# A change to a kernel

A Trainium2 kernel in raw Bass. Each change is traced through the code before it is run; then its result is given, and at the end why.

## The inputs

From the reference program:

~~~python
kernel_name = 'mk_gnn_resnorm_d2_gnn_r8_c708e9'
~~~

The reference program's inputs, by name, type and shape:

~~~text
x: float32 [12500, 128]
src: int32 [200000]
dst: int32 [200000]
edge_attr3_1x32: float32 [200000, 1, 32]
edge_type_5: int32 [200000]
edge_weight1: float32 [200000, 1]
L0_gnn_w1: float32 [640, 128]
L0_gnn_b1: float32 [640]
L0_gnn_g1: float32 [128]
L0_gnn_be1: float32 [128]
L0_gnn_w2: float32 [640, 128]
L0_gnn_b2: float32 [640]
L0_gnn_g2: float32 [128]
L0_gnn_be2: float32 [128]
L1_gnn_W_in: float32 [128, 128]
L1_gnn_Wf1: float32 [32, 128]
L1_gnn_bf1: float32 [128]
L1_gnn_Wf2: float32 [128, 128]
L1_gnn_bf2: float32 [128]
L1_gnn_Wo1: float32 [128, 128]
L1_gnn_bo1: float32 [128]
L1_gnn_Wo2: float32 [128, 128]
L1_gnn_bo2: float32 [128]
~~~

## The kernel

This version passes the check below. Parts that the changes do not touch are left out, as marked.

~~~python
import numpy as np
import concourse.bass as bass
from concourse import mybir
from contextlib import ExitStack
N, E, D, T, RBF = 12500, 200000, 128, 5, 32
EPS = 1e-5
P = 128
TD = T * D
WINDOW = 128
GROUP_TILES = 4
GROUP_EDGES = GROUP_TILES * P
HALF_TILES = 2 * GROUP_TILES
ITER_TILES = 2 * HALF_TILES
COLS_HALF = HALF_TILES * P
ITERS = -(-E // (ITER_TILES * P))
HALVES = 2 * ITERS + 2
TILES = ITERS * ITER_TILES
GATHER_SLOTS = 4
PAIRS = ITERS // 2
MSG_SLOTS = 4
MSG_COLS = 16 * 512
COLS = TILES + GATHER_SLOTS * HALF_TILES
GROUPS = TILES // GROUP_TILES
RANGE_PARTS = GROUPS // GROUP_TILES
BLOCKS = -(-N // P)
NPAD = BLOCKS * P
WIDE = 512
WIDE_STEPS = -(-N // WIDE)
CHUNKS = -(-NPAD // WIDE)
NBUF = CHUNKS * WIDE
X_PARTS = 5
X_COLS = N // X_PARTS
BN_CHUNK = 500
SLOTS = 6
OUT_SLOTS = 8
TRANS_ITERS = BLOCKS // SLOTS
LOOP4Y = (CHUNKS - 1) // 4
LOOP8Y = (CHUNKS - 1) // OUT_SLOTS
STORE_LAG = 5
POOL_CHUNKS = CHUNKS - 3
HIGH = BLOCKS
HOT = GROUP_TILES * HIGH
ROW = D + 16
STEP_SLOTS = 8
HOT_SLOTS = 4
FIRST_ITERS = 56
GROUPS_IN = [FIRST_ITERS * GROUP_TILES, GROUPS - FIRST_ITERS * GROUP_TILES]
STEPS_IN = [g + BLOCKS - 1 for g in GROUPS_IN]
BESIDE = ITERS - FIRST_ITERS - 1
CHUNKS_IN = CHUNKS - 1
CHUNK_ITERS = ITERS - CHUNKS_IN
FIRST_STEPS = BESIDE * STEP_SLOTS
STEPS = FIRST_STEPS + STEPS_IN[1]
STEP_LOOPS = (STEPS_IN[1] - 2) // STEP_SLOTS
STEP_COLS = STEPS + 7
FAR = 1.0e6
EXP_LN_SET = 6
assert ITERS % 2 == 0 and FIRST_ITERS % 2 == 0 and CHUNK_ITERS % 2 == 0
assert X_COLS * X_PARTS == N and X_COLS % BN_CHUNK == 0 and GROUPS % 4 == 0
assert FIRST_STEPS >= STEPS_IN[0] and FIRST_STEPS <= WIDE and HOT <= WIDE and 4 * LOOP4Y == OUT_SLOTS * LOOP8Y == CHUNKS - 1
def gnn_program(nc, dram, out):
    f32, bf16, i32, i16 = mybir.dt.float32, mybir.dt.bfloat16, mybir.dt.int32, mybir.dt.int16
    ALU, ACT, AX = mybir.AluOpType, mybir.ActivationFunctionType, mybir.AxisListType
    ds = bass.ds
    ctx = ExitStack()
    with ctx:
        def sb(name, shape, dt=f32):
            return ctx.enter_context(nc.sbuf_tensor(name, shape, dt))
        def pb(name, shape):
            return ctx.enter_context(nc.psum_tensor(name, shape, f32))
        def sem(name):
            return ctx.enter_context(nc.semaphore(name))
        table = [nc.dram_tensor(f"messages_{i}", (NPAD, TD), f32).ap() for i in range(2)]
        htable = nc.dram_tensor("h_in", (NBUF, D), f32).ap()
        x1_rows = nc.dram_tensor("x1_rows", (CHUNKS * P, WIDE), f32).ap()
        sorted_rows = nc.dram_tensor("sorted_rows", (TILES * P, ROW), f32).ap()
        dst_rows = nc.dram_tensor("dst_rows", (RANGE_PARTS + 1, 4 * GROUP_EDGES), i16).ap()
        base_dram = nc.dram_tensor("group_base", (RANGE_PARTS, 4), i32).ap()
        span_dram = nc.dram_tensor("group_span", (RANGE_PARTS, 4), i32).ap()
        buf_x = sb("buf_x", [P, NBUF])
        buf_a = sb("buf_a", [P, NBUF])
        src_idx = sb("src_idx", [P, COLS], i32)
        msg_idx = sb("msg_idx", [P, COLS], i32)
        dst_local = sb("dst_local", [P, COLS])
        cutoff = sb("cutoff", [P, COLS])
        base_row = sb("base_row", [1, GROUPS + 4], i32)
        base_bc = sb("base_bc", [P, GROUPS], i32)
        span_bc = sb("span_bc", [P, GROUPS], i32)
        flag_f = sb("flag_f", [P, 1])
        flag_i = sb("flag_i", [P, 1], i32)
        idx_stage = sb("idx_stage", [P, GATHER_SLOTS, HALF_TILES], i32)
        edge_rows = sb("edge_rows", [P, 2 * HALF_TILES * ROW])
        onehot = sb("onehot", [P, 2, HALF_TILES, WINDOW])
        work = sb("work", [P, 10 * WIDE])
        x_onehot = sb("x_onehot", [P, GROUP_TILES, WIDE])
        x_rem = sb("x_rem", [P, GROUP_TILES])
        h_stage = sb("h_stage", [P, 2, P])
        ones_d = sb("ones_d", [P, P])
        iota_f = sb("iota_f", [P, WIDE])
        part_i = sb("part_i", [P, 1], i32)
        part_f = sb("part_f", [P, 1])
        w_types = [sb(f"w_types_{i}", [P, TD]) for i in range(2)]
        b_types = [sb(f"b_types_{i}", [P, TD]) for i in range(2)]
        gamma = [sb(f"gamma_{i}", [P, 1]) for i in range(2)]
        beta = [sb(f"beta_{i}", [P, 1]) for i in range(2)]
        w_in = sb("w_in", [P, D])
        ident = sb("ident", [P, P])
        wf1 = sb("wf1", [RBF + 1, D])
        wf2 = sb("wf2", [P, D])
        biases = sb("biases", [1, 2, D])
        bias_rest = sb("bias_rest", [1, 2, 2, D])
        bias_parts = sb("bias_parts", [1, 3, 2, D], bf16)
        bias_rows = sb("bias_rows", [3, 2, D], bf16)
        ones_rows = sb("ones_rows", [3, P], bf16)
        filter_bias = sb("filter_bias", [P, D])
        biased = sb("biased", [P, WIDE])
        cut_stage = sb("cut_stage", [P, 2, HALF_TILES])
        wo1 = sb("wo1", [P, D])
        bo1 = sb("bo1", [P, 1])
        wo2 = sb("wo2", [P, D])
        src_high = sb("src_high", [P, COLS], bf16)
        earlier = sb("earlier", [P, P], bf16)
        ones_b = sb("ones_b", [P, P], bf16)
        first_place = sb("first_place", [P, 2, HOT])
        block_end = sb("block_end", [P, 2])
        block_end_i = sb("block_end_i", [P, 1], i32)
        beyond_blocks = sb("beyond_blocks", [P, 1])
        bn_mv = sb("bn_mv", [P, 2])
        bn_scale = sb("bn_scale", [P, 1])
        bn_shift = sb("bn_shift", [P, 1])
        bn_tmp = sb("bn_tmp", [P, 2])
        eps_col = sb("eps_col", [P, 1])
        zero_col = sb("zero_col", [P, 1])
        half_col = sb("half_col", [P, 1])
        bn_cols = [first_place[:, 0, 0:N // BN_CHUNK * 6], work[:, 0:N // BN_CHUNK * 6]]
        bn_raw = [c.rearrange("p (c s) -> p c s", s=6) for c in bn_cols]
        ln_cols = msg_idx[:, 0:OUT_SLOTS * 40].bitcast(f32)
        ln_raw = ln_cols[:, 0:OUT_SLOTS * 24].rearrange("p (c s) -> p c s", s=6)
        ln_mv = ln_cols[:, OUT_SLOTS * 24:OUT_SLOTS * 32].rearrange("p (c s) -> p c s", s=2)
        ln_log, ln_rstd = (ln_cols[:, OUT_SLOTS * (32 + 4 * i):OUT_SLOTS * (36 + 4 * i)] for i in range(2))
        half_cols = HALF_TILES * D
        gathered = [[c.rearrange("p (t n) -> p t n", t=HALF_TILES) for c in (
            edge_rows[:, 0:half_cols], edge_rows[:, half_cols:2 * half_cols],
            spare[:, at:at + half_cols], spare[:, at + half_cols:at + 2 * half_cols])]
            for spare, at in ((buf_x, 0), (buf_a, 3 * WIDE))]
        msg_halves = [c[:, h * HALF_TILES * ROW:(h + 1) * HALF_TILES * ROW].rearrange("p (t n) -> p t n", t=HALF_TILES)
                      for c in (edge_rows, buf_a[:, MSG_COLS:MSG_COLS + 2 * HALF_TILES * ROW]) for h in range(2)]
        out_rows = work[:, 0:SLOTS * TD].rearrange("p (q n) -> p q n", q=SLOTS)
        stage5 = work[:, :].rearrange("p (a j n) -> p a j n", a=5, j=2)
        abs_z, relu_z, log_z, soft = (stage5[:, a] for a in range(4))
        soft_halves = [stage5[:, 3], stage5[:, 2]]
        high_hot = work[:, SLOTS * TD:SLOTS * TD + 2 * HOT].bitcast(bf16).rearrange("p (h j n) -> p h j n", h=2, j=2)
        picked = work[:, 3 * WIDE:3 * WIDE + 2 * HOT].rearrange("p (j n) -> p j n", j=2)
        lanes = work[:, 3 * WIDE + 2 * HOT:3 * WIDE + 4 * HOT].rearrange("p (j n) -> p j n", j=2)
        lane_counts = first_place[:, 1, :].bitcast(bf16).rearrange("p (i n) -> p i n", i=2)
        place_stage = work[:, SLOTS * TD + 3 * HOT:SLOTS * TD + 3 * HOT + 2 * HALF_TILES].rearrange("p (h t) -> p h t", h=2)
        x1_stage = buf_a[:, 2 * WIDE:3 * WIDE]
        rows_in = buf_a[:, 2 * WIDE:2 * WIDE + STEP_SLOTS * GROUP_TILES * ROW].rearrange("p (q t n) -> p q t n", q=STEP_SLOTS, t=GROUP_TILES)
        x_in, squares, centred = (work[:, i * WIDE:(i + 1) * WIDE] for i in range(3))
        square_sum, sd, rstd = (buf_a[:, 10432 + 8 * i:10436 + 8 * i] for i in range(3))
        h_rows = buf_a[:, 8 * WIDE:9 * WIDE]
        y_rows = [c[:, i * WIDE:(i + 1) * WIDE] for c in (edge_rows, onehot[:, :, :, :].rearrange("p h t n -> p (h t n)"))
                  for i in range(4)]
        dst_bc = buf_a[:, 0:COLS_HALF].bitcast(i16).rearrange("p (h n) -> p h n", h=2)
        h_edge = buf_a[:, 6144:7168].rearrange("p (j n) -> p j n", j=2)
        h_win = buf_a[:, 7168:7680].rearrange("p (h j n) -> p h j n", h=2, j=2)
        x_dst = buf_a[:, 7680:8192]
        x_h = buf_a[:, 5632:5632 + P]
        places = msg_idx
        f_sb = buf_a[0:RBF + 1, 10496:10496 + 4 * GROUP_EDGES].rearrange("p (h j n) -> p h j n", h=2, j=2)
        spread = onehot[:, :, :, :].rearrange("p h t n -> p h (t n)")
        step_hot = [work[:, i * WIDE:(i + 1) * WIDE].rearrange("p (t n) -> p t n", t=GROUP_TILES) for i in (2, 3, 8, 9)]
        window_at = dst_local[:, 0:STEP_COLS]
        step_group = dst_local[0:1, STEP_COLS:2 * STEP_COLS].bitcast(i32)
        step_column = src_high[0:1, 0:2 * STEP_COLS].bitcast(i32)
        x1_in = buf_a[:, 12 * WIDE:16 * WIDE].rearrange("p (q n) -> p q n", q=4)
        spare_hots = [x_onehot[:, 2 * i:2 * i + 2, :].rearrange("p a (t n) -> p (a t) n", n=WINDOW) for i in range(2)]
        hots = [onehot[:, 0], onehot[:, 1]] + spare_hots
        dst_groups = buf_a[0:RANGE_PARTS, 0:4 * GROUP_EDGES].bitcast(i32).rearrange("p (g n) -> p g n", g=4)
        dst_short = buf_a[0:RANGE_PARTS, 4 * GROUP_EDGES:6 * GROUP_EDGES].bitcast(i16)
        dst_tiles = onehot[:, :, :, :].rearrange("p h t n -> p (h t n)")[:, 0:COLS].bitcast(i32)
        src_split = onehot[:, :, :, :].rearrange("p h t n -> p (h t n)")[:, 0:COLS].bitcast(i32)
        type_tiles = edge_rows[:, 0:COLS].bitcast(i32)
        block_counts = [x_onehot[:, i, 0:HOT] for i in range(2)]
        block_ends, end_column = x_onehot[:, 2, 0:HOT], x_onehot[:, 3, 0:HIGH]
        step_reached = x_onehot[:, 3, HIGH:HIGH + (STEPS + 2) // 2].bitcast(bf16)
        iota_i = x_onehot[:, 0, :].bitcast(i32)
        range_f = x_onehot[0:RANGE_PARTS, 1, 0:8].rearrange("p (a g) -> p a g", a=2)
        range_i = x_onehot[0:RANGE_PARTS, 1, 8:16].bitcast(i32).rearrange("p (a g) -> p a g", a=2)
        off_f = x_onehot[0:RANGE_PARTS, 1, 16:24].rearrange("p (a g) -> p a g", a=2)
        limits = x_onehot[0:RANGE_PARTS, 1, 24:27]
        banks = pb("banks", [P, 8 * WIDE])
        ps_a = [banks[:, 2 * i * WIDE:2 * (i + 1) * WIDE] for i in range(3)]
        ps_b = [banks[:, (4 + i) * WIDE:(5 + i) * WIDE] for i in range(4)]
        ps_z = [ps_a[0][:, j * WIDE:(j + 1) * WIDE] for j in range(2)]
        ps_w = [ps_a[1][:, j * WIDE:(j + 1) * WIDE] for j in range(2)]
        ps_sums = [[bank[:, j * WINDOW:(j + 1) * WINDOW] for j in range(2)]
                   for bank in (ps_b[0], ps_b[1], ps_b[3], ps_a[0][:, WIDE:2 * WIDE])]
        ps_extra = ps_b[2]
        ps_counts = [ps_b[3][:, 0:HOT], ps_a[1][:, 0:HOT]]
        ps_before = [ps_a[0][:, WIDE:WIDE + HOT], ps_a[1][:, WIDE:WIDE + HOT]]
        ps_steps = [ps_b[2][:, 0:FIRST_STEPS], ps_b[3][:, 0:STEPS_IN[1]]]
        ps_seg = [ps_b[2][:, 0:P], ps_b[0][:, 0:P], ps_b[1][:, 0:P]]
        ps_h, ps_c = ps_b[0:2], ps_b[2:4]
        ps_mean, ps_hrows, ps_xrows = ps_w[0], ps_w[1], ps_b[2]
        ps_iota = ps_a[0][:, 0:WINDOW]
        ps_step_iota = ps_b[3][:, WIDE - P:WIDE]
        s_range_in, s_edges_in, s_const_in = sem("range_in"), sem("edges_in"), sem("const_in")
        s_x_in = [sem(f"x_in_{i}") for i in range(X_PARTS)]
        s_iota, s_setup = sem("iota_made"), sem("setup_step")
        s_short, s_short_out = sem("rows_shortened"), sem("short_rows_out")
        s_range_out, s_range_back = sem("range_stored"), sem("range_back")
        s_parts_in, s_bias_split = sem("bias_rows_in"), sem("bias_split")
        s_bn, s_bn_sd = [sem(f"bn_step_{i}") for i in range(2)], [sem(f"bn_sd_{i}") for i in range(2)]
        s_h_ready = [sem(f"h_ready_{i}") for i in range(2)]
        s_mm_done = [sem(f"transform_done_{i}") for i in range(2)]
        s_row_ready = [sem(f"rows_ready_{i}") for i in range(2)]
        s_row_out = [[sem(f"rows_out_{i}_{q}") for q in range(SLOTS)] for i in range(2)]
        s_clear = [sem(f"acc_cleared_{i}") for i in range(2)]
        s_idx = [sem(f"idx_ready_{i}") for i in range(3)]
        s_gather = [[sem(f"gathered_{h}_{j}") for j in range(2)] for h in range(GATHER_SLOTS)]
        s_onehot = [sem(f"onehot_ready_{i}") for i in range(2)]
        s_agg = [sem(f"agg_ready_{i}") for i in range(2)]
        s_acc = [sem(f"acc_done_{i}") for i in range(2)]
        s_xoh = [sem(f"extra_onehot_{i}") for i in range(3)]
        s_xagg = [sem(f"extra_agg_{i}") for i in range(3)]
        s_xt_in = sem("x_chunk_in")
        s_y, s_mean, s_yc, s_sq, s_sd, s_rsd = (sem(n) for n in (
            "y_done", "mean_ready", "centred", "squares_summed", "sd_done", "sd_inverted"))
        s_rows, s_x1, s_hrow = sem("rows_turned"), sem("x1_done"), sem("h_rows_ready")
# ... lines 231 to 258 left out
        SUMS = 8
        AHEAD = 3
        def scattered(uses):
            return uses * (16 * HALF_TILES)
        RANGE_LINKS = 11
        def turns(engine, first, end, rolled=False):
            if rolled:
                with engine.Fori(first, end) as r:
                    yield r
            else:
                yield from range(first, end)
# ... lines 270 to 288 left out
                def store_messages(n, q):
                    sp.wait_ge(s_row_ready[rnd], n + (1 + SLOT3))
                    sp.dma_start(table[rnd][ds(n * P, P), :], out_rows[:, q, :]).then_inc(s_row_out[rnd][q], 16)
# ... lines 292 to 300 left out
            def load_attributes(h, half):
                sp.dma_start(f_sb[0:RBF, h, :, :], dram["attr"][ds(half * (2 * RBF), 2 * RBF), :]
                             .rearrange("(j r) n -> r j n", j=2)).then_inc(s_f_in[h], 16)
            def load_ends(h, half):
                sp.dma_start(dst_bc[:, h, :], dst_flat[0:1, ds(half * COLS_HALF, COLS_HALF)].broadcast_to([P, COLS_HALF])
                             ).then_inc(s_edge_in[h], 16)
# ... lines 307 to 309 left out
            def load_x(m):
                sp.dma_start(x_in, dram["xT"][:, ds(m * WIDE, WIDE)]).then_inc(s_xt_in, 16)
            def store_chunk(m):
                sp.wait_ge(s_hrow, m + (1 + SLOT2))
                sp.dma_start(htable[ds(m * WIDE, WIDE), :].rearrange("(b p) n -> p b n", p=P),
                             h_rows.rearrange("p (b n) -> p b n", b=4)).then_inc(s_hout, 16)
                sp.wait_ge(s_x1, m + (1 + SLOT2))
                sp.dma_start(x1_rows[ds(m * P, P), :], x1_stage).then_inc(s_x1out, 16)
# ... lines 318 to 325 left out
            def load_windows(h, bases):
                for j in range(2):
                    sp.dma_start(h_win[:, h, j, :], htable[ds(bases[j], WINDOW), :]).then_inc(s_win_in[h], 16)
            def load_bases(r):
                return nc.values_load_multi_w_load_instructions(
                    base_row[0:1, ds(r * 4, 4)], engines=[mybir.EngineType.SP], min_val=0, max_val=N - WINDOW,
                    skip_runtime_bounds_check_because="computed as a minimum with N - WINDOW")[1]
            bases = load_bases(0)
            flag = nc.sync.value_load(flag_i[0:1, 0:1], min_val=0, max_val=1)
            def first_windows():
                for h in range(2):
                    load_windows(h, bases[2 * h:2 * h + 2])
            def last_chunk():
                store_chunk(CHUNKS_IN)
                sp.wait_ge(s_hout, 16 * CHUNKS + 16)
                sp.wait_ge(s_x1out, 16 * CHUNKS + 16)
            def load_steps(k, j, n, used):
                groups = nc.values_load_multi_w_load_instructions(
                    step_group[0:1, ds(k, 4)], engines=[mybir.EngineType.SP], min_val=0,
                    max_val=(GROUPS - 1) * GROUP_EDGES, skip_runtime_bounds_check_because="computed from the sorted places")[1]
                for i in range(n):
                    q = j + i
                    sp.wait_ge(s_seg, used + q)
                    sp.dma_start(rows_in[:, q, :, :].rearrange("p t n -> p (t n)"),
                                 sorted_rows[ds(groups[i], GROUP_EDGES), :].rearrange("(p t) n -> p (t n)", p=P)
                                 ).then_inc(s_step_in[q], 16)
# ... lines 352 to 396 left out
            def load_x1(m):
                sp.dma_start(x1_in[:, m % 4, :], x1_rows[m * P:(m + 1) * P, :]).then_inc(s_x1_in[m % 4], 16)
            def store_rows(m):
                sp.wait_ge(s_fin[m >= POOL_CHUNKS], m + 1 - POOL_CHUNKS * (m >= POOL_CHUNKS))
                sp.dma_start(out[m * WIDE:(m + 1) * WIDE, :].rearrange("(b p) n -> p b n", p=P),
                             y_rows[m % OUT_SLOTS].rearrange("p (b n) -> p b n", b=4)).then_inc(s_fin_out[m % OUT_SLOTS], 16)
# ... lines 403 to 472 left out
            def normalise(q):
                for b in range(4):
                    row, cols = q * 4 + b, y_rows[q][:, b * P:(b + 1) * P]
                    last = nc.gpsimd.tensor_scalar(cols, cols, ln_mv[:, row, 0:1], ln_rstd[:, row:row + 1],
                                                   ALU.subtract, ALU.mult)
                last.then_inc(s_fin[0], 1)
# ... lines 479 to 488 left out
        def _(act):
# ... lines 490 to 494 left out
                def normalised(n, j):
                    act.wait_ge(s_mm_done[rnd], n + 1)
                    nc.scalar.activation(h_stage[:, j % 2, :], feat[:, ds(n * P, P)], ACT.Relu,
                                         bias=bn_shift[:, 0:1], scale=bn_scale[:, 0:1]).then_inc(s_h_ready[rnd], 1)
# ... lines 499 to 556 left out
            def inverse_deviation(steps, q, chunks):
                act.wait_ge(s_ln_mv, steps * 4 + 4 * chunks)
                act.sem_inc(s_ln_turn, 1)
                rows = slice(q * 4, (q + chunks) * 4)
                nc.scalar.activation(ln_log[:, rows], ln_mv[:, rows, 1], ACT.Ln, bias=eps_col[:, 0:1]).then_inc(s_ln, 1)
                act.wait_ge(s_ln, steps + 1)
                act.sem_inc(s_ln_turn, 1)
                nc.scalar.activation(ln_rstd[:, rows], ln_log[:, rows], ACT.Exp, scale=-0.5).then_inc(s_ln, 1)
            def softplus_chunks(r, first):
                for j in range(OUT_SLOTS):
                    m = r * OUT_SLOTS + j
                    out_softplus(m, j % 2)
                    if j % 2 and not (first and j == 1):
                        inverse_deviation(m - 3, (j - 3) % OUT_SLOTS, 2)
            softplus_chunks(0, True)
# ... lines 572 to 577 left out
        def _(dve):
            chain_sem, chain_at = None, 0
            def begin_chain(s, at=0):
                nonlocal chain_sem, chain_at
                chain_sem, chain_at = s, at
            def link(ins):
                nonlocal chain_at
                chain_at += 1
                ins.then_inc(chain_sem, 1)
                dve.wait_ge(chain_sem, chain_at)
# ... lines 588 to 604 left out
            def set_up():
# ... lines 606 to 616 left out
                link(nc.vector.tensor_scalar(src_split, src_idx[:, :], 7, None, ALU.arith_shift_right))
                link(nc.vector.tensor_copy(src_high[:, :], src_split))
                full, rest = divmod(E, P)
                if rest:
# ... lines 621 to 630 left out
                link(nc.vector.memset(ones_rows[:, :], 1.0))
                link(nc.vector.memset(ones_b[:, :], 1.0))
                link(nc.vector.tensor_scalar(earlier[:, :], iota_f[:, 0:P], part_f[:, 0:1], None, ALU.is_gt))
                link(nc.vector.tensor_scalar(beyond_blocks[:, :], part_f[:, :], float(BLOCKS), float(2 * STEPS),
# ... lines 635 to 645 left out
            def node_stats(rnd, feat, c):
                nc.vector.bn_stats(bn_raw[rnd][:, ds(c, 1), :].rearrange("p o s -> p (o s)"),
                                   feat[:, ds(c * BN_CHUNK, BN_CHUNK)]).then_inc(s_bn[rnd], 1)
# ... lines 649 to 662 left out
                def add_bias(n, q, stored):
                    dve.wait_ge(s_mm_done[rnd], n + (1 + SLOT2))
                    dve.wait_ge(s_row_out[rnd][q], stored)
                    nc.vector.tensor_tensor(out_rows[:, q, :], ps_a[q % 3][:, 0:TD], b_types[rnd][:, :],
                                            ALU.add).then_inc(s_row_ready[rnd], 1)
# ... lines 668 to 672 left out
            def stage_indices(p, half, slot):
                rows = msg_idx if p < 2 else places
                nc.vector.tensor_copy(idx_stage[:, slot, :], rows[:, ds(half * HALF_TILES, HALF_TILES)]).then_inc(s_idx[p], 1)
            def build_onehot(p, half, slot):
                shape = [P, HALF_TILES, WINDOW]
                nc.vector.tensor_tensor(
                    hots[slot], ps_iota.unsqueeze(1).broadcast_to(shape),
                    dst_local[:, ds(half * HALF_TILES, HALF_TILES)].unsqueeze(2).broadcast_to(shape),
                    ALU.is_equal).then_inc(s_onehot[p], 1)
            def build_high(p, it, h):
                shape = [P, HALF_TILES, HIGH]
                nc.vector.tensor_tensor(
                    high_hot[:, h, :, :].rearrange("p j (t n) -> p (j t) n", t=GROUP_TILES),
                    ps_iota[:, 0:HIGH].unsqueeze(1).broadcast_to(shape),
                    src_high[:, ds(it * ITER_TILES + h * HALF_TILES, HALF_TILES)].unsqueeze(2).broadcast_to(shape),
                    ALU.is_equal).then_inc(s_hot[p], 1)
            def count_lanes(k, h, j, i):
                dve.wait_ge(s_hot[0], k + 1)
                dve.wait_ge(s_count, k * 2 + (j + 1))
                nc.vector.tensor_tensor(lane_counts[:, i, :], lane_counts[:, i, :], high_hot[:, h, j, :], ALU.add
                                        ).then_inc(s_count, 1)
            def load_lanes(i):
                if i:
                    dve.wait_ge(s_picked, 2 * FIRST_ITERS)
                nc.vector.tensor_copy(lanes[:, 0, :], first_place[:, i, :]).then_inc(s_passed, 1)
            def pair_lanes(k, h, i):
                dve.wait_ge(s_hot[1], k + 1)
                dve.wait_ge(s_passed, k + (i + 1))
                nc.vector.tensor_tensor(lanes[:, 1, :], lanes[:, 0, :], high_hot[:, h, 0, :], ALU.add).then_inc(s_paired, 1)
            def pick_places(k, h):
                dve.wait_ge(s_paired, k + 1)
                dve.wait_ge(s_placed, k + SLOT2)
                nc.vector.tensor_tensor(picked, lanes, high_hot[:, h, :, :], ALU.mult).then_inc(s_picked, 1)
            def pass_lanes(k, h):
                dve.wait_ge(s_picked, k + 1)
                nc.vector.tensor_tensor(lanes[:, 0, :], lanes[:, 1, :], high_hot[:, h, 1, :], ALU.add).then_inc(s_passed, 1)
            def add_places(k, h):
                dve.wait_ge(s_picked, k + 1)
                dve.wait_ge(s_placed_out, k + 1)
                nc.vector.tensor_reduce(place_stage[:, h, :].rearrange("p (j t) -> p j t", j=2),
                                        picked.rearrange("p j (t n) -> p j t n", t=GROUP_TILES), AX.X,
                                        ALU.add).then_inc(s_placed, 1)
            def keep_places(it, h, k):
                dve.wait_ge(s_placed, k + (1 + SLOT2))
                nc.vector.tensor_copy(places[:, ds(it * ITER_TILES + h * HALF_TILES, HALF_TILES)], place_stage[:, h, :]
                                      ).then_inc(s_placed_out, 1)
            def keep_counts():
                begin_chain(s_first)
                dve.wait_ge(s_closed, 2)
                for i in range(2):
                    link(nc.vector.tensor_copy(block_counts[i].rearrange("p (n t) -> p n t", t=GROUP_TILES),
                                               ps_counts[i].rearrange("p (t n) -> p n t", t=GROUP_TILES)))
                    link(nc.vector.tensor_copy(first_place[:, i, :], ps_before[i]))
# ... lines 726 to 747 left out
            def steps_reached():
                begin_chain(s_reached)
                for i in range(2):
                    n = (FIRST_STEPS, STEPS_IN[1])[i]
                    link(nc.vector.tensor_scalar(step_reached[:, i * FIRST_STEPS:i * FIRST_STEPS + n], iota_f[:, 0:n],
                                                 block_end[:, i:i + 1], None, ALU.is_ge))
# ... lines 754 to 768 left out
            def accumulate(p, acc, r, h, j, bases, slot):
                g = r * 4 + (2 * h + j)
                dve.wait_ge(s_agg[p], r * 2 + (h + 1))
                dve.wait_ge(s_acc[p], g + SUMS)
                at = acc[:, ds(bases[2 * h + j], WINDOW)]
                nc.vector.tensor_tensor(at, at, ps_sums[slot][j], ALU.add).then_inc(s_acc[p], 1)
            def beyond_window(p, acc, r, h):
                for j in range(2):
# ... lines 777 to 788 left out
                    with dve.Fori(0, WIDE_STEPS) as b:
# ... lines 790 to 798 left out
                        at = acc[:, ds(b * WIDE, WIDE)]
                        nc.vector.tensor_tensor(at, at, ps_extra[:, :], ALU.add)
                    nc.vector.drain()
            def load_bases(r):
                return nc.values_load_multi_w_load_instructions(
                    base_row[0:1, ds(r * 4, 4)], engines=[mybir.EngineType.DVE], min_val=0, max_val=N - WINDOW,
                    skip_runtime_bounds_check_because="computed as a minimum with N - WINDOW")[1]
            def y_chunk(m):
                dve.wait_ge(s_xt_in, m * 16 + 16)
                chunk = buf_x[:, ds(m * WIDE, WIDE)]
                nc.vector.scalar_tensor_tensor(out=chunk, in0=x_in, scalar=2.0, in1=chunk, op0=ALU.mult,
                                               op1=ALU.add).then_inc(s_y, 1)
            def centre(m):
                dve.wait_ge(s_mean, m + 1)
                dve.wait_ge(s_rows, m + SLOT2)
                nc.vector.tensor_tensor(centred, buf_x[:, ds(m * WIDE, WIDE)], ps_mean, ALU.subtract).then_inc(s_yc, 1)
# ... lines 815 to 852 left out
            def round_loop(p, acc, first, end, i, beyond):
                for r2 in turns(dve, first // 2, end // 2, beyond):
                    for u in range(2):
                        r = r2 * 2 + u
                        bases = load_bases(r)
                        for h in range(2):
                            round_half(p, acc, r, u, h, i, bases, beyond)
            def hots_ahead(p):
                for half in range(1, AHEAD):
                    build_onehot(p, half, half)
            def count_beyond():
                round_loop(0, buf_a, 0, FIRST_ITERS, 0, True)
                round_loop(0, buf_a, FIRST_ITERS, ITERS, 1, True)
                dve.wait_ge(s_acc[0], GROUPS + SUMS)
                with dve.Fori(0, CHUNKS_IN) as c:
                    node_stats(1, buf_a, c)
# ... lines 869 to 891 left out
            def chunk_step(r, u, first):
                m = r - CHUNK_ITERS
                bases = load_bases(r)
                if not first:
                    scale_rows(m - 1)
                dve.wait_ge(s_acc[1], r * 4 + SUMS)
# ... lines 898 to 946 left out
            def soft_half(k, h):
                for j in range(2):
                    dve.wait_ge(s_act, k * 6 + (6 + j))
                    nc.vector.scalar_tensor_tensor(out=soft_halves[h][:, j, :], in0=ps_z[j], scalar=0.0,
                                                   in1=abs_z[:, j, :], op0=ALU.max, op1=ALU.add).then_inc(s_soft, 1)
            def spread_half(it, h):
                dve.wait_ge(s_edge_in[h], it * 16 + 16)
                for j in range(2):
                    nc.vector.tensor_scalar(spread[:, h, j * WIDE:(j + 1) * WIDE], dst_bc[:, h, j * WIDE:(j + 1) * WIDE],
                                            part_f[:, 0:1], None, ALU.is_equal).then_inc(s_spread, 1)
            def stage_cutoff(it, h):
                nc.vector.tensor_copy(cut_stage[:, h, :],
                                      cutoff[:, ds(it * ITER_TILES + h * HALF_TILES, HALF_TILES)]).then_inc(s_cut, 1)
# ... lines 960 to 981 left out
                            tile = slice(t * D, (t + 1) * D)
                            at = h_edge[:, ds(j, 1), tile].rearrange("p o n -> p (o n)")
                            cut = cut_stage[:, h, ds(j * GROUP_TILES + t, 1)]
                            last = nc.vector.scalar_tensor_tensor(out=at, in0=ps_w[0][:, tile], scalar=cut, in1=at,
                                                                  op0=ALU.mult, op1=ALU.add)
                        last.then_inc(s_xadd, 1)
                    nc.vector.drain()
            def step_onehot(k, q, loaded):
                shape = [P, GROUP_TILES, P]
                dve.wait_ge(s_step_in[q], loaded)
                dve.wait_ge(s_seg, k + 1 + (STEP_SLOTS - HOT_SLOTS))
                nc.vector.scalar_tensor_tensor(
                    out=step_hot[q % HOT_SLOTS], in0=rows_in[:, q, :, D:D + 1].broadcast_to(shape),
                    scalar=window_at[:, ds(k, 1)], in1=ps_step_iota.unsqueeze(1).broadcast_to(shape),
                    op0=ALU.subtract, op1=ALU.is_equal).then_inc(s_step_hot, 1)
            def load_columns(k):
                return nc.values_load_multi_w_load_instructions(
                    step_column[0:1, ds(k, 4)], engines=[mybir.EngineType.DVE], min_val=0, max_val=NPAD - P,
                    skip_runtime_bounds_check_because="computed from the sorted places")[1]
            def add_segment(k, q, column, bank):
                dve.wait_ge(s_seg, k + (1 + STEP_SLOTS))
                dve.wait_ge(s_added, k + SLOT2)
                at = buf_x[:, ds(column, P)]
                nc.vector.tensor_tensor(at, at, ps_seg[bank], ALU.add).then_inc(s_added, 1)
            def convolution_step(r, u, uses, beyond, adding=False, last_turn=False):
                for h in range(2):
                    k = r * 2 + h
                    if adding:
                        turn = r - (FIRST_ITERS + 1)
                        columns = load_columns(turn * STEP_SLOTS + 4 * h)
                    def add_step(i):
                        q = 4 * h + i
                        n = turn * STEP_SLOTS + q
                        if not last_turn or q + 2 < STEP_SLOTS:
                            step_onehot(n + 2, (q + 2) % STEP_SLOTS, turn * 16 + 16 * ((q + 2) // STEP_SLOTS + 1))
                        add_segment(n, q, columns[i], 0)
                    spread_half(r + h, 1 - h)
                    if adding:
                        add_step(0)
                    dve.wait_ge(s_hcopy, k * 2 + ((2 + SLOT2) if beyond else SLOT2))
                    stage_cutoff(r + h, 1 - h)
                    if adding:
                        add_step(1)
                    if beyond:
                        spread_beyond(r, h)
                    dve.wait_ge(s_cut, k + 4)
                    messages = msg_halves[2 * u + h]
                    if uses is not None:
                        dve.wait_ge(s_scat[2 * u + h], scattered(uses))
                    stage_indices(2, k, 2 * u + h)
                    nc.vector.tensor_copy(messages[:, :, D],
                                          src_idx[:, ds(r * ITER_TILES + h * HALF_TILES, HALF_TILES)]).then_inc(s_tagged, 1)
                    soft_half(k + 1, 1 - h)
                    dve.wait_ge(s_w, k + 1)
                    for j in range(2):
                        dve.wait_ge(s_msg, k * 2 + (j + SLOT2))
                        tiles = "p (t n) -> p t n"
                        in_tiles = biased.rearrange(tiles, t=GROUP_TILES)
                        nc.vector.tensor_tensor(in_tiles, ps_w[j].rearrange(tiles, t=GROUP_TILES),
                                                filter_bias[:, :].unsqueeze(1).broadcast_to([P, GROUP_TILES, D]),
                                                ALU.add).then_inc(s_biased, 1)
                        dve.wait_ge(s_biased, k * 2 + (j + 1))
                        dve.wait_ge(s_hcopy, k * 2 + (j + 1 + SLOT2))
                        nc.vector.tensor_tensor(messages[:, j * GROUP_TILES:(j + 1) * GROUP_TILES, 0:D], in_tiles,
                                                h_edge[:, j, :].rearrange(tiles, t=GROUP_TILES), ALU.mult
                                                ).then_inc(s_msg, 1)
                        if adding:
                            add_step(2 + j)
            scale_rows(CHUNKS_IN - 1)
            dve.wait_ge(s_acc[1], GROUPS + SUMS)
            y_chunk(CHUNKS_IN)
            stage_cutoff(0, 0)
            dve.wait_ge(s_cut, 2)
            spread_half(0, 0)
            centre(CHUNKS_IN)
            for c in (edge_rows, buf_a[:, MSG_COLS:MSG_COLS + 2 * HALF_TILES * ROW]):
                nc.vector.memset(c.rearrange("p (t n) -> p t n", n=ROW)[:, :, D:ROW], 0.0).then_inc(s_cut, 1)
            scale_rows(CHUNKS_IN)
            soft_half(0, 0)
            dve.wait_ge(s_cut, 4)
            dve.wait_ge(s_placed_out, 2 * ITERS + SLOT2)
            dve.wait_ge(s_zeroed, CHUNKS)
            def convolution(beyond):
                convolution_step(0, 0, None, beyond)
                nc.vector.tensor_copy(ps_step_iota, iota_f[:, 0:P]).then_inc(s_cleared, 1)
                steps_reached()
                step_table()
                dve.wait_ge(s_cleared, 1)
                convolution_step(1, 1, None, beyond)
                for r2 in turns(dve, 1, FIRST_ITERS // 2, beyond):
                    for u in range(2):
                        convolution_step(r2 * 2 + u, u, r2, beyond)
                convolution_step(FIRST_ITERS, 0, FIRST_ITERS // 2, beyond)
                step_onehot(0, 0, 16)
                step_onehot(1, 1, 16)
                convolution_step(FIRST_ITERS + 1, 1, FIRST_ITERS // 2, beyond, True)
                for r2 in turns(dve, FIRST_ITERS // 2 + 1, PAIRS - 1, beyond):
                    for u in range(2):
                        convolution_step(r2 * 2 + u, u, r2, beyond, True)
                convolution_step(ITERS - 2, 0, PAIRS - 1, beyond, True)
                convolution_step(ITERS - 1, 1, PAIRS - 1, beyond, True, True)
            with dve.If(flag > 0):
                convolution(True)
            with dve.Else():
                convolution(False)
            def last_steps(k, q, loaded, columns, more):
                if more:
                    step_onehot(k + 2, (q + 2) % STEP_SLOTS, loaded + 16 * ((q + 2) // STEP_SLOTS + 1))
                add_segment(k, q, columns[q % 4], 1 + q % 2)
            for q in range(2):
                step_onehot(FIRST_STEPS + q, q, BESIDE * 16 + 16)
            for r in turns(dve, 0, STEP_LOOPS):
                for q in range(STEP_SLOTS):
                    k = r * STEP_SLOTS + (FIRST_STEPS + q)
                    if q % 4 == 0:
                        columns = load_columns(k)
                    last_steps(k, q, r * 16 + BESIDE * 16, columns, True)
            for k in range(FIRST_STEPS + STEP_LOOPS * STEP_SLOTS, STEPS):
                if k % 4 == 0:
                    columns = load_columns(k)
                last_steps(k, k % STEP_SLOTS, k // STEP_SLOTS * 16, columns, k + 2 < STEPS)
            def out_soft(m, s):
                dve.wait_ge(s_fact, m * 4 + 5)
                nc.vector.tensor_tensor(soft[:, s, :], log_z[:, s, :], relu_z[:, s, :], ALU.add).then_inc(s_fsoft, 1)
            def add_x1(m, q, loaded, stored):
                dve.wait_ge(s_fo, m + (1 + SLOT2))
                dve.wait_ge(s_x1_in[q % 4], loaded)
                dve.wait_ge(s_fin_out[q], stored)
                nc.vector.tensor_tensor(y_rows[q], ps_w[q % 2], x1_in[:, q % 4, :], ALU.add).then_inc(s_fy, 1)
            def row_statistics(m, q):
                dve.wait_ge(s_fy, m + (1 + SLOT2))
                for b in range(4):
                    nc.vector.bn_stats(ln_raw[:, q * 4 + b, :], y_rows[q][:, b * P:(b + 1) * P]).then_inc(s_fst, 1)
                dve.wait_ge(s_fst, m * 4 + 4)
                dve.sem_inc(s_ln_turn, 1)
                for b in range(4):
                    nc.vector.bn_aggr(ln_mv[:, q * 4 + b, :], ln_raw[:, q * 4 + b, :]).then_inc(s_ln_mv, 1)
            def output_step(m, q, loaded, stored, more):
                if more:
                    out_soft(m + 1, 1 - q % 2)
                add_x1(m, q, loaded, stored)
                row_statistics(m, q)
            out_soft(0, 0)
            with dve.Fori(0, LOOP8Y) as r:
                for q in range(OUT_SLOTS):
                    output_step(r * OUT_SLOTS + q, q, r * 32 + 16 * (q // 4 + 1), r * 16 + 16, True)
            output_step(CHUNKS - 1, 0, 32 * LOOP8Y + 16, 16 * LOOP8Y + 16, False)
            for m in range(POOL_CHUNKS, CHUNKS):
                dve.wait_ge(s_ln, m // 2 * 2 + 2)
                for b in range(4):
                    row, cols = m % OUT_SLOTS * 4 + b, y_rows[m % OUT_SLOTS][:, b * P:(b + 1) * P]
                    last = nc.vector.tensor_scalar(cols, cols, ln_mv[:, row, 0:1], ln_rstd[:, row:row + 1],
                                                   ALU.subtract, ALU.mult)
                last.then_inc(s_fin[1], 1)
        @block.tensor
        def _(pe):
            for rnd in range(2):
                pe.sem_inc(s_mm_done[rnd], SLOT2)
                pe.sem_inc(s_row_ready[rnd], SLOT3)
                for q in range(SLOTS):
                    pe.sem_inc(s_row_out[rnd][q], 16)
            for p in range(2):
                pe.sem_inc(s_acc[p], SUMS)
            for s in [s_hout, s_x1out] + s_fin_out:
                pe.sem_inc(s, 16)
            for s in (s_yc, s_sd, s_rsd, s_rows, s_x1, s_hrow, s_soft, s_fsoft, s_msg, s_hcopy,
                      s_fz, s_fo, s_fy, s_added, s_placed, s_placed_out):
                pe.sem_inc(s, SLOT2)
            for s in (s_act, s_fact, s_xagg[2], s_xadd, s_count):
                pe.sem_inc(s, 1)
            pe.sem_inc(s_seg, STEP_SLOTS)
            pe.wait_ge(s_const_in, 18 * 16)
            def transform(rnd):
                def transform_block(n, j):
                    pe.wait_ge(s_h_ready[rnd], n + 1)
                    pe.wait_ge(s_row_ready[rnd], n + 1)
                    nc.tensor.matmul(ps_a[j % 3][:, 0:WIDE], h_stage[:, j % 2, :], w_types[rnd][:, 0:WIDE],
                                     start=True, stop=True)
                    nc.tensor.matmul(ps_a[j % 3][:, WIDE:TD], h_stage[:, j % 2, :], w_types[rnd][:, WIDE:TD],
                                     start=True, stop=True).then_inc(s_mm_done[rnd], 1)
                with pe.Fori(0, TRANS_ITERS) as r:
                    for j in range(SLOTS):
                        transform_block(r * SLOTS + j, j)
                for n in range(TRANS_ITERS * SLOTS, BLOCKS):
                    transform_block(n, n)
            def aggregate(p, r2, u, h, beyond, between=None):
                r = r2 * 2 + u
                slot = 2 * u + h
                rows_in_slot = gathered[p][slot]
                hot = hots[h if beyond else slot]
                for j in range(2):
                    if j and between:
                        between()
                    g = r * 4 + (2 * h + j)
                    pe.wait_ge(s_gather[2 * u + h][j], r2 * (16 * GROUP_TILES) + 16 * GROUP_TILES * (1 + p * PAIRS))
                    pe.wait_ge(s_onehot[p], r * 2 + (h + 1))
                    if j == 0:
                        pe.wait_ge(s_acc[p], g + 2)
                    for t in range(GROUP_TILES):
                        last = nc.tensor.matmul(ps_sums[slot][j], rows_in_slot[:, j * GROUP_TILES + t, :], hot[:, j * GROUP_TILES + t, :],
                                                start=(t == 0), stop=(t == GROUP_TILES - 1))
                last.then_inc(s_agg[p], 1)
                if beyond:
                    for j in range(2):
                        g = r * 4 + (2 * h + j)
                        with pe.Fori(0, WIDE_STEPS) as b:
                            pe.wait_ge(s_xoh[p], g * WIDE_STEPS + b + 1)
                            for t in range(GROUP_TILES):
                                last = nc.tensor.matmul(ps_extra[:, :], rows_in_slot[:, j * GROUP_TILES + t, :], x_onehot[:, t, :],
                                                        start=(t == 0), stop=(t == GROUP_TILES - 1))
                            last.then_inc(s_xagg[p], 1)
            def mean(m):
                pe.wait_ge(s_y, m + 1)
                pe.wait_ge(s_yc, m + SLOT2)
                nc.tensor.matmul(ps_mean, ones_d[:, :], buf_x[:, ds(m * WIDE, WIDE)], start=True, stop=True
                                 ).then_inc(s_mean, 1)
            def rows(m):
                pe.wait_ge(s_yc, m + (1 + SLOT2))
                pe.wait_ge(s_hrow, m + SLOT2)
                pe.wait_ge(s_x1, m + SLOT2)
                for b in range(4):
                    tile = slice(b * P, (b + 1) * P)
                    nc.tensor.matmul(ps_hrows[:, tile], centred[:, tile], w_in[:, :], start=True, stop=True)
                    last = nc.tensor.matmul(ps_xrows[:, tile], centred[:, tile], ident[:, :], start=True, stop=True)
                last.then_inc(s_rows, 1)
            def round_loop(p, first, end, beyond):
                for r2 in turns(pe, first // 2, end // 2, beyond):
                    for u in range(2):
                        for h in range(2):
                            aggregate(p, r2, u, h, beyond)
            def count_round(beyond):
                round_loop(0, 0, ITERS, beyond)
                pe.wait_ge(s_count, 4 * ITERS + 1)
                pe.wait_ge(s_acc[0], GROUPS + SUMS)
                for i in range(2):
                    nc.tensor.matmul(ps_counts[i], ones_b[:, :], lane_counts[:, i, :], start=True, stop=True)
                    nc.tensor.matmul(ps_before[i], earlier[:, :], lane_counts[:, i, :], start=True, stop=True
                                     ).then_inc(s_closed, 1)
            def rank_beyond():
                round_loop(1, 0, ITERS, True)
                with pe.Fori(0, CHUNKS_IN) as m:
                    mean(m)
                    rows(m)
            def rank_round():
                round_loop(1, 0, CHUNK_ITERS, False)
                for r2 in turns(pe, CHUNK_ITERS // 2, PAIRS):
                    for u in range(2):
                        aggregate(1, r2, u, 0, False, lambda: mean(r2 * 2 + (u - CHUNK_ITERS)))
                        aggregate(1, r2, u, 1, False, lambda: rows(r2 * 2 + (u - CHUNK_ITERS)))
            for rnd in range(2):
                transform(rnd)
                if rnd == 0:
                    pe.wait_ge(s_setup, RANGE_LINKS + 21)
                    pe.wait_ge(s_parts_in, 48)
                    flag = nc.tensor.value_load(flag_i[0:1, 0:1], min_val=0, max_val=1)
                with pe.If(flag > 0):
                    if rnd == 0:
                        count_round(True)
                    else:
                        rank_beyond()
                with pe.Else():
                    if rnd == 0:
                        count_round(False)
                    else:
                        rank_round()
            mean(CHUNKS_IN)
            rows(CHUNKS_IN)
            def filter_in(k, h, f_count):
                for j in range(2):
                    pe.wait_ge(s_f_in[h], f_count)
                    pe.wait_ge(s_soft, k * 2 + (j - 1 + SLOT2))
                    nc.tensor.matmul(ps_z[j], wf1[:, :], f_sb[:, h, j, :], start=True, stop=True).then_inc(s_z, 1)
            pe.wait_ge(s_cut, 1)
            filter_in(0, 0, 16)
            def sum_segment(k, q, bank):
                pe.wait_ge(s_step_hot, k + 1)
                pe.wait_ge(s_added, k + (1 if bank else 2))
                for t in range(GROUP_TILES):
                    last = nc.tensor.matmul(ps_seg[bank], rows_in[:, q, t, 0:D], step_hot[q % HOT_SLOTS][:, t, :],
                                            start=(t == 0), stop=(t == GROUP_TILES - 1))
                last.then_inc(s_seg, 1)
            def convolution_step(r, beyond, adding):
                for h in range(2):
                    k = r * 2 + h
                    filter_in(k + 1, 1 - h, (r + h) * 16 + 16)
                    if adding:
                        turn = r - (FIRST_ITERS + 1)
                        sum_segment(turn * STEP_SLOTS + 4 * h, 4 * h, 0)
                    for j in range(2):
                        pe.wait_ge(s_win_in[h], r * 32 + 32)
                        pe.wait_ge(s_spread, k * 2 + (j + 1))
                        pe.wait_ge(s_hcopy, k * 2 + (j + 1))
                        for t in range(GROUP_TILES):
                            tile = slice(t * P, (t + 1) * P)
                            last = nc.tensor.matmul(ps_h[j][:, tile], spread[:, h, j * WIDE + t * P:j * WIDE + (t + 1) * P],
                                                    h_win[:, h, j, :], start=True, stop=True)
                    last.then_inc(s_hexp, 1)
                    if adding:
                        sum_segment(turn * STEP_SLOTS + (4 * h + 1), 4 * h + 1, 0)
                    if beyond:
                        with pe.Fori(0, 2) as j:
                            with pe.Fori(0, BLOCKS) as b:
                                step = (k * 2 + j) * BLOCKS + b
                                pe.wait_ge(s_msg, k * 2 + (SLOT2 - 1))
                                pe.wait_ge(s_xh_in, step * 16 + 16)
                                pe.wait_ge(s_xoh[2], step + 1)
                                pe.wait_ge(s_xadd, step + 1)
                                for t in range(GROUP_TILES):
                                    tile = slice(t * P, (t + 1) * P)
                                    last = nc.tensor.matmul(ps_w[0][:, tile], x_onehot[:, 0, tile], x_h, start=True,
                                                            stop=True)
                                last.then_inc(s_xagg[2], 1)
                    for j in range(2):
                        pe.wait_ge(s_soft, k * 2 + (j + 1 + SLOT2))
                        pe.wait_ge(s_msg, k * 2 + (j - 1 + SLOT2))
                        if beyond:
                            pe.wait_ge(s_xadd, (k * 2 + 2) * BLOCKS + 1)
                        for t in range(GROUP_TILES):
                            last = nc.tensor.matmul(ps_w[j][:, t * D:(t + 1) * D], soft_halves[h][:, j, t * P:(t + 1) * P],
                                                    wf2[:, :], start=True, stop=True)
                    last.then_inc(s_w, 1)
                    if adding:
                        for j in range(2):
                            sum_segment(turn * STEP_SLOTS + (4 * h + 2 + j), 4 * h + 2 + j, 0)
            def convolution(beyond):
                convolution_step(0, beyond, False)
                pe.wait_ge(s_reached, 2)
                for i in range(2):
                    n = (FIRST_STEPS, STEPS_IN[1])[i]
                    nc.tensor.matmul(ps_steps[i], ones_b[:, :], step_reached[:, i * FIRST_STEPS:i * FIRST_STEPS + n],
                                     start=True, stop=True).then_inc(s_steps, 1)
                for r in turns(pe, 1, FIRST_ITERS + 1, beyond):
                    convolution_step(r, beyond, False)
                for r in turns(pe, FIRST_ITERS + 1, ITERS, beyond):
                    convolution_step(r, beyond, True)
            with pe.If(flag > 0):
                convolution(True)
            with pe.Else():
                convolution(False)
            pe.wait_ge(s_hcopy, 4 * ITERS + SLOT2)
            pe.wait_ge(s_biased, 4 * ITERS)
            for r in turns(pe, 0, STEP_LOOPS):
                for q in range(STEP_SLOTS):
                    sum_segment(r * STEP_SLOTS + (FIRST_STEPS + q), q, 1 + q % 2)
            for k in range(FIRST_STEPS + STEP_LOOPS * STEP_SLOTS, STEPS):
                sum_segment(k, k % STEP_SLOTS, 1 + k % 2)
            pe.wait_ge(s_added, STEPS + SLOT2)
            def out_z(m, s):
                pe.wait_ge(s_fsoft, m + 1)
                nc.tensor.matmul(ps_z[s], wo1[:, :], buf_x[:, ds(m * WIDE, WIDE)], start=True, stop=True).then_inc(s_fz, 1)
            def out_rows_sum(m, s):
                pe.wait_ge(s_fy, m + 1)
                nc.tensor.matmul(ps_w[s], ones_rows[:, :], bias_rows[:, 1, :].unsqueeze(1).broadcast_to([3, 4, D]),
                                 start=True, stop=False)
                pe.wait_ge(s_fsoft, m + (1 + SLOT2))
                for t in range(4):
                    tile = slice(t * P, (t + 1) * P)
                    last = nc.tensor.matmul(ps_w[s][:, tile], soft[:, s, tile], wo2[:, :], start=False, stop=(t == 3))
                last.then_inc(s_fo, 1)
            def output_step(m, j):
                s = j % 2
                if j + 1 < CHUNKS:
                    out_z(m + 1, 1 - s)
                out_rows_sum(m, s)
            out_z(0, 0)
            with pe.Fori(0, LOOP4Y) as r:
                for j in range(4):
                    output_step(r * 4 + j, j)
            output_step(CHUNKS - 1, CHUNKS - 1)
def kernel(**inputs):
    import concourse.bacc as bacc
    from concourse.bass_utils import run_bass_kernel_spmd
    def tiles(name, padding=0):
        a = np.asarray(inputs[name]).reshape(E)
        return np.ascontiguousarray(np.pad(a, (0, COLS * P - E), constant_values=padding).reshape(COLS, P).T)
    x = np.pad(np.asarray(inputs["x"]), ((0, NBUF - N), (0, 0)))
    dst = np.asarray(inputs["dst"])
    attr = np.pad(np.asarray(inputs["edge_attr3_1x32"]).reshape(E, RBF), ((0, HALVES * 2 * GROUP_EDGES - E), (0, 0)))
    arrays = {
        "xT": np.ascontiguousarray(x.T),
        "src": tiles("src", NPAD - 1), "dst": tiles("dst"), "etype": tiles("edge_type_5"), "cutoff": tiles("edge_weight1"),
        "dst_groups": np.pad(dst, (0, GROUPS * GROUP_EDGES - E), mode="edge").reshape(RANGE_PARTS, 4 * GROUP_EDGES),
        "src_groups": np.pad(np.asarray(inputs["src"]), (0, GROUPS * GROUP_EDGES - E), constant_values=NPAD - 1
                             ).reshape(RANGE_PARTS, 4 * GROUP_EDGES),
        "first_w": np.array([[3.0 ** (P // 2 - p), 2 * 3.0 ** (P // 2 - p)] for p in range(P)], np.float32),
        "attr": np.ascontiguousarray(attr.reshape(HALVES, 2, GROUP_EDGES, RBF).transpose(0, 1, 3, 2)
                                     ).reshape(HALVES * 2 * RBF, GROUP_EDGES),
# ... lines 1369 to 1379 left out
    dram = {n: nc.dram_tensor(f"in_{n}", a.shape, mybir.dt.from_np(a.dtype), kind="ExternalInput").ap()
            for n, a in arrays.items()}
    out = nc.dram_tensor("out", (NBUF, D), mybir.dt.float32, kind="ExternalOutput").ap()
# ... lines 1383 to 1386 left out
~~~

## The check

Each version is built for the chip and then run in the instruction-level simulator with its race detector on. The run must end, and the outputs must be finite and agree with the reference within bounds. A version can fail by a data race, a semaphore race, a deadlock, NaN or inf, wrong values, a read of memory that it has not written, or a refusal by the build. The simulator fills memory that was never written with NaN and refuses most reads of bytes that still belong to an earlier tile.

## Change 1, to the kernel above

~~~diff
--- before.py
+++ after.py
@@ -42,6 +42,7 @@
 HOT = GROUP_TILES * HIGH
 ROW = D + 16
 STEP_SLOTS = 8
+WARM_MATMULS = 6
 HOT_SLOTS = 4
 FIRST_ITERS = 56
 GROUPS_IN = [FIRST_ITERS * GROUP_TILES, GROUPS - FIRST_ITERS * GROUP_TILES]
@@ -1164,6 +1165,9 @@
                         transform_block(r * SLOTS + j, j)
                 for n in range(TRANS_ITERS * SLOTS, BLOCKS):
                     transform_block(n, n)
+            def keep_warm():
+                for _ in range(WARM_MATMULS):
+                    nc.tensor.matmul(ps_extra[:, :], ones_b[:, :], src_high[:, 0:WIDE], start=True, stop=True)
             def aggregate(p, r2, u, h, beyond, between=None):
                 r = r2 * 2 + u
                 slot = 2 * u + h
@@ -1180,6 +1184,8 @@
                     for t in range(GROUP_TILES):
                         last = nc.tensor.matmul(ps_sums[slot][j], rows_in_slot[:, j * GROUP_TILES + t, :], hot[:, j * GROUP_TILES + t, :],
                                                 start=(t == 0), stop=(t == GROUP_TILES - 1))
+                    if not beyond:
+                        keep_warm()
                 last.then_inc(s_agg[p], 1)
                 if beyond:
                     for j in range(2):
~~~

### Trace

1. Hunks.
 - Hunk 1 adds `WARM_MATMULS = 6`.
 - Hunk 2 adds `keep_warm()` on the PE. It issues six matmuls into `ps_extra[:, :]`, with stationary operand `ones_b` and moving operand `src_high[:, 0:WIDE]`, `start=True, stop=True`, and no wait or increment.
 - Hunk 3 calls it in `aggregate`, inside `for j in range(2)`, when `not beyond`. That is twice per call, before `last.then_inc(s_agg[p], 1)`.

2. Sizes. ITERS = ceil(200000/2048) = 98, TILES = 1568, COLS = 1568 + 32 = 1600. `src_high` is [128, 1600] bf16, so columns 0:512 are in range. `ones_b` is [128, 128] bf16. The output is 512 fp32, exactly one 2 KiB bank. Both operands are bf16 in SBUF and the output is fp32 in PSUM, so these are legal matmuls by the Trainium skill's PSUM page. The constant affects nothing else.

3. Are the operands written before the first read? `link(nc.vector.tensor_copy(src_high[:, :], src_split))` and `link(nc.vector.memset(ones_b[:, :], 1.0))` are in `set_up`, which is partly left out. The PE does `pe.wait_ge(s_setup, RANGE_LINKS + 21)` before the first `count_round`, and the closing matmuls of that round already read `ones_b`. `build_high` reads `src_high` throughout the same rounds. The exact link numbers are not printed, so this point is not fully settled, but nothing printed contradicts it.

4. Does `last.then_inc` move? `last` is still the fourth aggregation matmul of j = 1, since `keep_warm` does not assign it. The `s_agg` increment stays on that instruction, and the six matmuls follow it. The count is unchanged: one per half.

5. Which bank does `ps_extra` occupy? `ps_b[2]` is `banks[:, 6*512:7*512]`, bank 6. The sums use `ps_b[0]`, `ps_b[1]`, `ps_b[3]` and the second half of `ps_a[0]`: banks 4, 5, 7 and 1. `ps_iota` is in bank 0. `start=True` therefore clears written-bits of bank 6 alone, and no open sum group is damaged.

6. Other names on bank 6: `ps_steps[0]`, `ps_seg[0]`, `ps_c[0]`, and `ps_mean, ps_hrows, ps_xrows = ps_w[0], ps_w[1], ps_b[2]`. The question is which of these are live while `aggregate` runs with `beyond` false.

7. Round p = 0: `count_round(False)` runs `round_loop(0, 0, ITERS, False)`. Trips r = 0, 49 and 97 each issue 24 warm matmuls into bank 6. The printed users of `ps_extra` on the DVE are under the beyond path, and `ps_steps[0]` and `ps_seg[0]` are written only in the convolution. No printed instruction holds live data in bank 6 here.

8. Round p = 1, first part: `round_loop(1, 0, CHUNK_ITERS, False)`, with CHUNKS = 25, CHUNKS_IN = 24 and CHUNK_ITERS = 74. For r = 0 to 73, no `rows` call has been made, so bank 6 is again idle on the printed lines.

9. Round p = 1, second part: r2 = 37 to 48. At r2 = 37, u = 0 the lambdas give m = 0. For h = 1 the PE order is:
 - j = 0 sums, then six warm matmuls;
 - j = 1: `between()` runs `rows(0)`. It waits for `s_yc`, `s_hrow` and `s_x1`, and writes `ps_xrows[:, tile]` with the four transposed tiles of `centred`, ending in `last.then_inc(s_rows, 1)`;
 - the waits on `s_gather` and `s_onehot`, then four sums into `ps_sums[slot][1]`;
 - six warm matmuls over all 512 columns of bank 6.

10. Is anything between `s_rows` and those six matmuls waiting for the reader of `ps_xrows`? A protection for reuse is in `rows`: `pe.wait_ge(s_x1, m + SLOT2)`, which delays the next `rows` until the previous chunk's x1 is done. `keep_warm` has no such wait. `s_gather` and `s_onehot` concern gathered rows and one-hots, not x1. The instruction that turns `ps_xrows` into `x1_stage` is on left-out lines (`scale_rows` is among them), but it needs `s_rows` and its completion is what `s_x1` reports; `store_chunk` then stores `x1_stage` after `s_x1`. So that reader and the warm writes are both released after `s_rows`, with no edge between them.

11. Middle and last trips: u = 1 gives m = 1, and r2 = 48, u = 1 gives m = 23. Each repeats the pattern. The following h = 0 aggregate adds further warm writes, also before the next `s_x1` wait. The final `rows(CHUNKS_IN)` is after all warm matmuls and is safe by itself.

12. Consequence. The skill's PSUM page says a TensorE write and another engine's access to the same bank and quadrant at once is a collision, and to semaphore-guard PSUM by bank and quadrant. If the write lands first, `ps_xrows` becomes column sums of `src_high` and x1 is finite but wrong, so value errors are a secondary outcome.

13. Weighing: operands, shapes, semaphore counts and open sum groups hold on the printed lines. The unordered overwrite of `ps_xrows` in bank 6 from m = 0 onward occurs on every schedule of the normal path, and the race detector meets it before the outputs are compared. The forecast is a data race on PSUM bank 6.

Verdict before the run: it fails with a data race (chance of passing: 5 in 100).

### Result

The version failed with a data race.

~~~text
PsumBankConflict: PSUM bank conflict (core 0): Activation READ(banks) and the earlier PE WRITE(banks) both use PSUM bank 6, partitions 0-31, and nothing orders them: the earlier instruction is PE instruction #7325 and engine Activation is only synchronized with PE instructions through #7315.
Prior Instruction I-71795 :  PE Matmult out=[dt.float32@banks_set+3072:[[4096, 128], [1, 512]]] in=[dt.bfloat16@src_high_set:[[1600, 128], [1, 512]], dt.bfloat16@ones_b_set:[[128, 128], [1, 128]]] start_tensor_calc=True stop_tensor_calc=True tile_size=(128, 128) tile_position=(0, 0) 
Current Instruction I-25193 : ACT Activation wait:S[sd_done]>=2 out=[dt.float32@work_set+512:[[5120, 128], [1, 128]], dt.float32@buf_a_set+10432:[[12800, 128], [1, 1]]] in=[dt.float32@banks_set+3072:[[4096, 128], [1, 128]], 0, 1, 0] func=ActivationFunctionType.Square  update:S[squares_summed]++1
~~~

## Trying a fix

Steps 9 and 10 found this. PE #7315 is the last matmul of `rows(0)`; four sums follow, then six warm matmuls ending at #7325. Activation's Square reads bank 6 synchronized only through #7315. Trips passing `between` need bank 6 for `ps_xrows`, so warming must skip them.

~~~diff
--- before.py
+++ after.py
@@ -1185,5 +1185,5 @@
                         last = nc.tensor.matmul(ps_sums[slot][j], rows_in_slot[:, j * GROUP_TILES + t, :], hot[:, j * GROUP_TILES + t, :],
                                                 start=(t == 0), stop=(t == GROUP_TILES - 1))
-                    if not beyond:
+                    if not beyond and between is None:
                         keep_warm()
                 last.then_inc(s_agg[p], 1)
~~~

Warm matmuls remain in all 98 counting trips and the first 74 ranking trips, where no printed instruction of another engine uses bank 6. Every one now precedes `rows(0)` in PE order, so `s_rows` also orders them before the Activation read. No count or allocation changes. The remaining risk is a left-out line that uses bank 6 or rewrites `src_high` without following the PE; the failed run passed those earlier warm matmuls, which makes that small. Chance of passing: 93 in 100.

The patched version passed the check.

The run confirms that the guard removes the conflict; the patched version was not run on a chip. It cures the fault and gives up the warm matmuls of the last 24 ranking trips, 576 in all, those before `rows(0)` among them although nothing printed endangers these. The cause's "so warming must skip them" is too strong: for the warm writes after `rows(m)`, a wait such as `pe.wait_ge(s_x1, m + (1 + SLOT2))` before them could order them too, if the left-out lines let chunk m finish while the PE waits there. This was not run. The wait `m + SLOT2` that `rows(m)` already makes would not do, since it covers only the chunk before. Another bank is not at hand in these trips: the printed names put `ps_iota`, the sums, `ps_mean` and `ps_hrows` in the other seven. The forecast weighed left-out lines by the failed run and left them open.

## Why change 1 failed

The Trainium skill's PSUM page gives the deciding rule: two engines that use one bank and quadrant need a semaphore between them, whatever the addresses. Before the change, on the normal path, the next printed writer of bank 6 after each `rows` but the last was the next `rows`, behind `pe.wait_ge(s_x1, m + SLOT2)`. A chip is at risk too (not run): a collision error, or a Square over overwritten values.

The trace in hindsight. Step 6 is false in part: it counts `ps_mean` and `ps_hrows` among the names on bank 6, but they are `ps_w[0]` and `ps_w[1]`, the halves of `ps_a[1]`, in banks 2 and 3; of that line only `ps_xrows` is on bank 6. The verdict does not rest on the slip. Steps 9 and 10 decided it, and their missing edge holds.

Step 10 guessed at left-out lines: it looked to the instruction that fills `x1_stage` and named `scale_rows`. The message names a ScalarE `Square`, another reader of the same bank. Step 3 left the order of `set_up` open; the patched version keeps the same operands and passes, which settles that for the simulator. The wrong values of step 12 were not observed, since the race stopped the run first.

To carry over. When filler matmuls are added to a PE stream, check every alias of their output bank for accesses by another engine that nothing orders with the filler at each call site, including callbacks run between the calls; the wait that guards the next real writer does not guard a filler issued before it.
